# A change to a kernel

A Trainium2 kernel in raw Bass. Each change is traced through the code before it is run; then its result is given, and at the end why.

## The inputs

From the reference program:

~~~python
kernel_name = 'mk_seq_postln_d1_jaxref_r8_b83ff8'
~~~

The reference program's inputs, by name, type and shape:

~~~text
L0_attn_x: float32 [16, 256, 128]
L0_attn_Wq: float32 [128, 128]
L0_attn_bq: float32 [128]
L0_attn_Wk: float32 [128, 128]
L0_attn_bk: float32 [128]
L0_attn_Wv: float32 [128, 128]
L0_attn_bv: float32 [128]
L0_attn_Wo: float32 [128, 128]
L0_attn_bo: float32 [128]
L0_attn_head_mask: float32 [16]
L0_ffn_Wfc_s: float32 [128, 512]
L0_ffn_bfc_s: float32 [512]
L0_ffn_Wproj_s: float32 [512, 128]
L0_ffn_bproj_s: float32 [128]
L0_ffn_Wr: float32 [128, 8]
L0_ffn_Wfc: float32 [8, 128, 512]
L0_ffn_bfc: float32 [8, 512]
L0_ffn_Wproj: float32 [8, 512, 128]
L0_ffn_bproj: float32 [8, 128]
~~~

## The kernel

This version passes the check below. Parts that the changes do not touch are left out, as marked.

~~~python
from contextlib import ExitStack
import concourse.bass as bass
from concourse import mybir
F32 = mybir.dt.float32
BF16 = mybir.dt.bfloat16
F16 = mybir.dt.float16
ACT = mybir.ActivationFunctionType
ALU = mybir.AluOpType
AX_X = mybir.AxisListType.X
P = 128
D = 128
HEADS = 16
DH = D // HEADS
BATCHES = 16
SEQ = 256
TOKENS = BATCHES * SEQ
TILES = SEQ // P
HALF = HEADS // 2
PAIRS = HEADS // 2
QUADS = HEADS // 4
EPS = 1e-5
SCORE_SCALE = float(DH) ** -0.5
TERMS = 3
BAND = 32
BANDS = P // BAND
IN_BAND = HEADS // BANDS
# ... lines 27 to 36 stand in the diff
class Batch:
    def __init__(self, n):
        self.n = n
        self.par = n % 2
        self.half = n // 2
    def exists(self):
        return 0 <= self.n < BATCHES
def ring_order():
    at = {("q", 0): 0, ("k", 0): 1}
    for t in range(STEPS):
        for p in range(PAIRS):
            if Batch(t - 2).exists():
                at["pair", t - 2, p] = len(at)
            if p == Q_AT and Batch(t + 1).exists():
                at["q", t + 1] = len(at)
            if p == K_AT and Batch(t + 1).exists():
                at["k", t + 1] = len(at)
            if p == TURN_AT and turned_in(t) is not None:
                at["turned", turned_in(t)] = len(at)
            if p == LOGIT_AT and turned_in(t) is not None:
                at["logits", turned_in(t)] = len(at)
            if p == LOGIT_AT and t in COUNT_STEPS:
                at["counts", COUNT_STEPS[t]] = len(at)
    return at
def turned_in(t):
    g = (t - 6) // 2
    return g if t % 2 == 0 and 0 <= g < TURNED_EARLY else None
def halved_in(t):
    return turned_in(t + 1)
def run_steps(step):
    for t in range(STEPS):
        step(t)
def build_attention(nc, a):
    ctx = ExitStack()
    with ctx:
        def sb(name, shape, dt=F32):
            return ctx.enter_context(nc.sbuf_tensor(name, shape, dt))
        def ps(name, shape, dt=F32):
            return ctx.enter_context(nc.psum_tensor(name, shape, dt))
        def sem(name):
            return ctx.enter_context(nc.semaphore(name))
        qk_rows = nc.dram_tensor("qk_rows", [2, 2 * TERMS, DH, HEADS, SEQ], F16, kind="Internal").ap()
        wq = sb("wq", [D, D])
        wk = sb("wk", [D, D])
        wv = sb("wv", [D, D])
        wo = sb("wo", [D, D])
        wo_masked = sb("wo_masked", [D, D])
        bq = sb("bq", [D, 1])
        bk = sb("bk", [D, 1])
        bv = sb("bv", [D, 1])
        mask_col = sb("mask_col", [D, 1])
        bo_row = sb("bo_row", [P, D])
        bv_masked = sb("bv_masked", [D, P])
        out_bias = sb("out_bias", [P, D])
        ident = sb("ident", [P, P])
        ident16 = sb("ident16", [P, P], F16)
        minus_half = sb("minus_half", [P, TILES])
        warm = sb("warm", [P, TILES])
        blank = sb("blank", [P, 2 * SEQ], F16)
        x_t = sb("x_t", [D, 3, SEQ])
        x_in = sb("x_in", [P, 2, TILES, D])
        xb = sb("xb", [P, TILES, D])
        z = sb("z", [P, TILES, D])
        qk = sb("qk", [D, 2, SEQ])
        qk_parts = sb("qk_parts", [D, 2, 2, 2, SEQ], F16)
        qk_stack = sb("qk_stack", [P, 2, 2, IN_BAND, SEQ], F16)
        q_stack, k_stack = qk_stack[:, :, 0], qk_stack[:, :, 1]
        v_aug = sb("v_aug", [P, 2, TILES, HEADS, 32])
        row_max = sb("row_max", [P, HEADS, TILES])
        max_scaled = sb("max_scaled", [P, 2, HALF * TILES])
        max_parts = sb("max_parts", [P, 2, MAX_PARTS, HALF * TILES], F16)
        max_t = sb("max_t", [MAX_PARTS * HALF * TILES, 2, P], F16)
        probs = sb("probs", [P, PROBS, 2, TILES, SEQ])
        av = sb("av", [P, 2, SEQ])
        sum_inv = sb("sum_inv", [P, 2 * HEADS])
        heads_out = sb("heads_out", [P, TILES, D])
        heads_t = sb("heads_t", [D, SEQ])
        stats = sb("stats", [P, TILES, 6])
        mean_var = sb("mean_var", [P, TILES, 2])
        var_eps = sb("var_eps", [P, TILES])
# ... lines 117 to 127 left out
        place = ring_order()
        def ring(key):
            return ring_ps[:, place[key] % 2]
        def ring16(key):
            return ring(key)[:, 0].rearrange("p t q -> p (t q)").bitcast(F16)
        def filled(key):
            return place[key] + 1
# ... lines 135 to 237 left out
        def _(pool):
# ... lines 239 to 303 left out
            def step(t):
# ... lines 305 to 311 left out
                placer.send(PLACED.get(t, (0, 0))[0])
# ... lines 313 to 320 left out
                placer.send(PLACED.get(t, (0, 0))[1])
            run_steps(step)
        @block.scalar
        def _(act):
# ... lines 325 to 383 left out
            def step(t):
# ... lines 385 to 416 left out
                if t in COUNT_STEPS:
                    share_gap(nc, act, a, COUNT_STEPS[t])
# ... lines 419 to 424 left out
                if t in COUNT_STEPS:
                    take_counts(COUNT_STEPS[t])
                if late.exists():
                    exp_pair(late, 7)
            act.wait_ge(consts_made, 2)
            nc.scalar.activation(warm[:], minus_half[:], ACT.Exp).then_inc(warmed, 1)
            act.wait_ge(qk_weights_in, 64)
            evacuate("q", Batch(0), bq)
            evacuate("k", Batch(0), bk)
            run_steps(step)
        @block.vector
        def _(dve):
            nc.vector.memset(blank[:], 0.0).then_inc(blank_made, 1)
            nc.vector.memset(k_stack, MAX_UNIT).then_inc(k_cleared, 1)
            nc.vector.memset(v_aug[:], 0.0).then_inc(bv_made, 1)
            dve.wait_ge(bv_made, 1)
            for s in range(2):
                nc.vector.memset(v_aug[:, :, :, s * HALF:(s + 1) * HALF, 16 * s + DH:16 * s + DH + 1], 1.0).then_inc(bv_made, 1)
            dve.wait_ge(weights_in, 64)
            nc.vector.tensor_tensor(bv_masked[:], bv[:].to_broadcast([D, P]), mask_col[:].to_broadcast([D, P]), ALU.mult)\
              .then_inc(bv_made, 1)
            nc.vector.tensor_tensor(wo_masked[:], wo[:], mask_col[:].to_broadcast([D, D]), ALU.mult).then_inc(bv_made, 1)
            dve.wait_ge(bias_ps, 1)
            dve.wait_ge(bcast_in, 16)
            nc.vector.tensor_tensor(out_bias[:], bias_sum, bo_row[:], ALU.add).then_inc(bias_made, 1)
            def largest(b, h):
                dve.wait_ge(scores_ready, HEADS * b.n + h + 1)
                if h % HALF == 0 and b.n >= 1:
                    dve.wait_ge(max_split, (2 * b.n + h // HALF - 1) * 3)
                nc.vector.tensor_reduce(row_max[:, h], s1_ps[:, h % 2], AX_X, ALU.max, negate=True).then_inc(max_done, 1)
            blocks = misc_ps[:].rearrange("p (n r) -> p n r", r=16)
            def invert_sums(b):
                dve.wait_ge(av_turned, b.n + 1)
                if b.n >= 1:
                    dve.wait_ge(heads_turned, b.n)
                nc.vector.reciprocal(sum_inv[:].unsqueeze(2), blocks[:, :, DH:DH + 1]).then_inc(normalised, 1)
            def normalise(b):
                dve.wait_ge(normalised, 2 * b.n + 1)
                nc.vector.tensor_tensor(heads_out[:].rearrange("p t (h d) -> p (t h) d", d=DH), blocks[:, :, 0:DH],
                                        sum_inv[:].unsqueeze(2).to_broadcast([P, 2 * HEADS, DH]), ALU.mult)\
                  .then_inc(normalised, 1)
            def add_residual(b):
                dve.wait_ge(y_ready, b.n + 1)
                if b.n >= 1:
                    dve.wait_ge(x1_made, 2 * b.n)
                dve.wait_ge(xb_made, b.n + 1)
                nc.vector.tensor_tensor(z[:], half_ps.rearrange("p (t d) -> p t d", d=D), xb[:], ALU.add).then_inc(z_made, 1)
            def take_stats(b):
                dve.wait_ge(z_made, b.n + 1)
                for t in range(TILES):
                    nc.vector.bn_stats(stats[:, t], z[:, t]).then_inc(stats_done, 1)
            def take_mean(b):
                dve.wait_ge(stats_done, 4 * b.n + 2)
                if b.n >= 1:
                    dve.wait_ge(x1_made, 2 * b.n)
                for t in range(TILES):
                    nc.vector.bn_aggr(mean_var[:, t], stats[:, t]).then_inc(stats_done, 1)
            router = Router(nc, dve, a)
            def logits_taken(c):
                dve.wait_ge(ring_emptied, emptied(("logits", SHARES[c][1] // GROUP - 1)))
            def counts_taken(c):
                dve.wait_ge(ring_emptied, emptied(("counts", c)))
            def halve(g):
                dve.wait_ge(x1_made, 4 * g + 4)
                cut_rows(nc, dve, a, g)
            def step(t):
                now, last, gone = Batch(t - 1), Batch(t - 3), Batch(t - 4)
                if now.exists():
                    largest(now, 0)
                    largest(now, 1)
                if gone.exists():
                    add_residual(gone)
                if now.exists():
                    largest(now, 2)
                if gone.exists():
                    take_stats(gone)
                if now.exists():
                    largest(now, 3)
                if gone.exists():
                    take_mean(gone)
                if t == 3:
                    router.split()
# ... lines 507 to 513 stand in the diff
                    for h in range(4, 8):
# ... lines 515 to 521 stand in the diff
                    invert_sums(last)
                    normalise(last)
                if now.exists():
                    for h in range(8, 12):
# ... lines 526 to 532 stand in the diff
                    halve(halved_in(t))
# ... lines 534 to 546 stand in the diff
            def make_bias_sum():
                pe.wait_ge(bv_made, 5)
                pe.wait_ge(weights_in, 64)
                nc.tensor.matmul(bias_sum, bv_masked[:], wo[:], start=True, stop=True).then_inc(bias_ps, 1)
                pe.wait_ge(consts_made, 4)
            begun = [0]
            def begin(key):
                assert place[key] == begun[0]
                if begun[0] >= 2:
                    pe.wait_ge(ring_emptied, begun[0] - 1)
                begun[0] += 1
            def keep_clock(times):
                if begun[0] >= 2:
                    pe.wait_ge(ring_emptied, begun[0] - 1)
                for _ in range(times):
                    nc.tensor.matmul(ring_ps[:, begun[0] % 2, 1].rearrange("p t q -> p (t q)"), blank[:, 0:P], blank[:],
                                     start=True, stop=True)
            def band_of(stack, b, h, rows):
                lo = h // IN_BAND * BAND
                return stack[lo:lo + rows, b.par, h % IN_BAND]
            def wait_for_scores(b, h):
                if h % HALF == 0:
                    pe.wait_ge(stacks_in[b.par][h // HALF], 32 * (b.half + 1))
                if b.n >= 1 or h >= 2:
                    pe.wait_ge(max_done, HEADS * b.n + h - 1)
            def scores(b, h, t):
                mm = nc.tensor.matmul(s1_ps[:, h % 2, t], band_of(q_stack, b, h, TERM_ROWS)[:, t * P:(t + 1) * P],
                                      band_of(k_stack, b, h, TERM_ROWS), start=True, stop=True)
                if t == TILES - 1:
                    mm.then_inc(scores_ready, 1)
            def wait_for_shifted(b, n):
                p = n // 2
                if b.n == 0 and n == 0:
                    keep_clock(14)
                if n % HALF == 0:
                    pe.wait_ge(max_in[n // HALF], 32 * (b.n + 1))
                if n % 2 == 0:
                    begin(("pair", b.n, p))
            def shifted_scores(b, n, t):
                p, h, rows = n // 2, n ^ 4, TERM_ROWS + MAX_PARTS
                mm = nc.tensor.matmul(ring(("pair", b.n, p))[:, n % 2, t], band_of(k_stack, b, h, rows)[:, t * P:(t + 1) * P],
                                      band_of(q_stack, b, h, rows), start=True, stop=True)
                if n % 2 and t == TILES - 1:
                    mm.then_inc(ring_filled, 1)
            def quad(b, n):
                g = n ^ 1
                r, s = g // 2, g % 2
                pe.wait_ge(ring_emptied, emptied(("pair", b.n, 2 * n + 1)))
                if n == 0:
                    pe.wait_ge(v_evacuated, 2 * b.n + 2)
                    if b.n >= 1:
                        pe.wait_ge(av_evacuated, b.n)
                    else:
                        pe.wait_ge(bias_made, 1)
                for t in range(TILES):
                    for j in range(4):
                        mm = nc.tensor.matmul(av_ps[32 * j:32 * j + 32, r], v_aug[:, b.par, t, s * HALF + r * 4 + j],
                                              probs[:, (PAIRS * b.n + 2 * n + j // 2) % PROBS, j % 2, t], start=(s == 1 and t == 0),
                                              stop=(s == 0 and t == 1))
                mm.then_inc(quad_done, 1)
            def turn_max(b, half):
                pe.wait_ge(max_split, (2 * b.n + half) * 3 + 3)
                nc.tensor.transpose(turned_max, max_parts[:, half].rearrange("p r n -> p (r n)"), ident16[:])\
                  .then_inc(max_turned, 1)
            def project(which, b, w):
                key = (which, b.n)
                begin(key)
                if which == "q":
                    pe.wait_ge(xt_in[b.n % 3], 16 * (b.n // 3 + 1))
                nc.tensor.matmul(ring(key)[:, 0, 0], w[:], x_t[:, b.n % 3], start=True, stop=True).then_inc(ring_filled, 1)
            def project_v(b):
                for t in range(TILES):
                    mm = nc.tensor.matmul(half_ps[:, t * D:(t + 1) * D], x_t[:, b.n % 3, t * P:(t + 1) * P], wv[:],
                                          start=True, stop=True)
                mm.then_inc(v_projected, 1)
            def turn_av(b):
                pe.wait_ge(av_evacuated, b.n + 1)
                for t in range(TILES):
                    for r in range(2):
                        mm = nc.tensor.transpose(misc_ps[:, (t * 2 + r) * P:(t * 2 + r + 1) * P],
# ... lines 627 to 652 left out
            def step(t):
                ahead, new, now, late, last, gone = (Batch(t - back) for back in range(-1, 5))
                for p in range(PAIRS):
# ... lines 656 to 683 left out
                                pe.wait_ge(max_evacuated, 2 * late.n + 1)
                            turn_max(late, 1)
                    if p == 2 and now.exists():
                        if now.n == 0:
                            pe.wait_ge(weights_in, 64)
                        if late.exists():
                            pe.wait_ge(max_evacuated, 2 * late.n + 2)
                        project_v(now)
                        if not last.exists():
                            keep_clock(2)
                    if p == TURN_AT and turned_in(t) is not None:
                        turn(turned_in(t))
                    if p == 3:
                        if ahead.exists():
                            project("k", ahead, wk)
                        if not now.exists() and last.exists():
                            keep_clock(4)
                        if last.exists():
                            if now.exists():
                                pe.wait_ge(v_evacuated, 2 * now.n + 2)
                            elif late.exists():
                                pe.wait_ge(max_evacuated, 2 * late.n + 2)
                            else:
                                pe.wait_ge(z_made, gone.n + 1)
                            turn_av(last)
                        elif now.exists():
                            keep_clock(2)
                    if p == 4 and late.exists():
                        quad(late, 0)
                    elif p == 4 and now.exists():
                        keep_clock(3)
                    if p == 5:
                        if late.exists():
                            quad(late, 1)
                        elif now.exists():
                            keep_clock(3)
                        if now.exists():
                            if last.exists():
                                pe.wait_ge(normalised, 2 * last.n + 2)
                            else:
                                pe.wait_ge(v_evacuated, 2 * now.n + 2)
                            turn_max(now, 0)
                    if p == 6:
                        if last.exists():
                            if now.exists():
                                pe.wait_ge(max_evacuated, 2 * now.n + 1)
                            if not now.exists():
                                keep_clock(4)
                            turn_heads(last)
                        elif now.exists():
                            keep_clock(2)
                    if p == LOGIT_AT and turned_in(t) is not None:
                        find_logits(turned_in(t))
                    if p == LOGIT_AT and t in COUNT_STEPS:
                        count(COUNT_STEPS[t])
                    if p == 7:
                        if late.exists():
                            quad(late, 2)
                        elif now.exists():
                            keep_clock(3)
            pe.wait_ge(qk_weights_in, 64)
            project("q", Batch(0), wq)
            project("k", Batch(0), wk)
            make_bias_sum()
            pe.wait_ge(blank_made, 1)
            keep_clock(20)
            run_steps(step)
I32 = mybir.dt.int32
U32 = mybir.dt.uint32
EXPERTS = 8
SHARED = EXPERTS
ALL = EXPERTS + 1
HIDDEN = 512
CHUNKS = HIDDEN // P
FC, PROJ = 0, HIDDEN
BOTH = HIDDEN + CHUNKS * D
TOP = 2
TOKEN_TILES = TOKENS // P
GROUP = 4
GROUPS = TOKEN_TILES // GROUP
# ... lines 764 to 770 stand in the diff
ROW = D + 2
ROW16 = 2 * ROW
TABLE_LEN = -(-(SLOT_BLOCKS + 4) // 4) * 4
STAGES = 3
FIRST_CAST, FIRST_SPLIT = 3, 4
GATE, DEST = D, D + 1
NOWHERE = 1 << 20
# ... lines 778 to 784 stand in the diff
class Tile:
    def __init__(self, u, c, back, count):
        self.n = u * 4 + (c - back)
        self.buf = (c - back) % 4
        self.count = count
        self.fixed = isinstance(u, int)
    def exists(self):
        return not self.fixed or 0 <= self.n < self.count
    def since(self, n):
        return not self.fixed or self.n >= n
def run_tiles(step, steps):
    for s in range(steps):
        step(s // 4, s % 4)
def make_moe_buffers(nc, a, ctx):
    def sb(name, shape, dt=F32):
        return ctx.enter_context(nc.sbuf_tensor(name, shape, dt))
    a["x1_all"] = sb("x1_all", [P, TOKEN_TILES, D])
    a["rows1"] = sb("rows1", [P, TOKEN_TILES, ROW])
    a["rows2"] = sb("rows2", [P, TOKEN_TILES, ROW])
    a["w16"] = sb("w16", [P, 2, ALL, BOTH], F16)
    a["b16"] = sb("b16", [P, ALL + 1, P], F16)
    a["b_units_in"] = sb("b_units", [P, ALL, CHUNKS])
    a["wr16"] = sb("wr16", [D, 2, EXPERTS], F16)
    a["pick"] = sb("pick", [P, CHUNKS, P], F16)
    a["ident_h"] = sb("ident_h", [P, P], F16)
    a["before"] = sb("before", [P, P], BF16)
    a["ones16"] = sb("ones16", [P, P], BF16)
    a["counting"] = sb("counting", [P, TABLE_LEN], I32)
    a["number"] = sb("number", [P, TABLE_LEN])
    a["from_end"] = sb("from_end", [P, EXPERTS])
    a["block_start"] = sb("block_start", [P, MOST_BLOCKS])
    a["ones8"] = sb("ones8", [P, EXPERTS])
    a["not_first"] = [sb(f"not_first{c}", [P, EXPERTS, hi - lo]) for c, (lo, hi) in enumerate(SHARES)]
    a["w_router"] = sb("w_router", [D, EXPERTS])
    a["logits"] = sb("logits", [P, TOKEN_TILES, EXPERTS])
    a["hot"] = sb("hot", [P, TOP, TOKEN_TILES, EXPERTS])
    a["chosen"] = sb("chosen", [P, TOKEN_TILES, EXPERTS], BF16)
    a["gap"] = sb("gap", [P, TOKEN_TILES])
    a["exp_gap"] = sb("exp_gap", [P, TOKEN_TILES])
    a["in_tile"] = sb("in_tile", [P, COUNTS])
    a["ahead_of"] = sb("ahead_of", [P, COUNTS])
    a["slot_at"] = sb("slot_at", [P, TOP, TOKEN_TILES], U32)
    a["passing"] = sb("passing", [P, len(SHARES), EXPERTS])
    for name, width in (("taken", EXPERTS), ("blocks", EXPERTS), ("shift", EXPERTS), ("end", EXPERTS), ("free", 1)):
        a[name] = sb(name, [P, len(SHARES) + 1, width])
    most = max(hi - lo for lo, hi in SHARES)
    a["rest"] = sb("rest", [P, most, EXPERTS])
    a["best"] = sb("best", [P, TOP, most])
    a["score"] = sb("score", [P, most, EXPERTS])
    a["first"] = sb("first", [P, most])
    a["gate1"] = sb("gate1", [P, most])
    a["up_to"] = sb("up_to", [P, COUNTS])
    a["base2"] = sb("base2", [P, COUNTS])
    a["rank"] = sb("rank", [P, most, EXPERTS])
    a["over"] = sb("over", [P, most, EXPERTS])
    a["full"] = sb("full", [P, EXPERTS, MOST_BLOCKS])
    for name in ("extra", "fresh", "delta", "base", "some", "more"):
        a[name] = sb(name, [P, EXPERTS])
    for name in ("gap_made", "gap_exp", "chosen_made", "counts_copied", "slots_known", "routed", "router_split",
                 "weights_high", "weights_low", "biases_in", "units_in", "state_made"):
        a[name] = ctx.enter_context(nc.semaphore(name))
    a["weights_in"] = [ctx.enter_context(nc.semaphore(f"weights_in_{k}")) for k in range(STAGES)]
    a["rows_copied"] = [ctx.enter_context(nc.semaphore(f"rows_copied{c}")) for c in range(len(SHARES))]
    a["router_in"] = ctx.enter_context(nc.semaphore("router_in"))
    a["routing_consts"] = ctx.enter_context(nc.semaphore("routing_consts"))
    a["empty_row"] = sb("empty_row", [P, ROW])
    a["slots"] = nc.dram_tensor("slots", [SLOT_TILES * P, ROW], F32, kind="Internal").ap()
    a["results"] = nc.dram_tensor("results", [TOP * TOKENS, D], F32, kind="Internal").ap()
    a["empty_made"] = ctx.enter_context(nc.semaphore("empty_made"))
    a["x16"] = sb("x16", [D, TOKEN_TILES, 2, P], F16)
    for name in ("x_high", "x_low"):
        a[name] = ctx.enter_context(nc.semaphore(name))
    a["rows_placed"] = ctx.enter_context(nc.semaphore("rows_placed"))
    a["slots_emptied"] = [ctx.enter_context(nc.semaphore(f"slots_emptied{k}")) for k in range(2)]
def load_for_moe(sp, a, w_stage, b32, t):
    if t == 0:
        sp.dma_start(a["w_router"][:], a["w_r"]).then_inc(a["router_in"], 16)
    if t == 1:
        sp.dma_start(a["b_units_in"][:], a["b_units"]).then_inc(a["units_in"], 16)
        sp.wait_ge(a["routing_consts"], 2)
        for row in (0, 32):
            sp.dma_start(b32[row:row + CHUNKS, ALL], a["b_fc_shared"].rearrange("(c m) -> c m", m=P)).then_inc(a["biases_in"], 16)
            sp.dma_start(b32[row:row + 1, 0:ALL], a["b_proj"].unsqueeze(0)).then_inc(a["biases_in"], 16)
    e = t - FIRST_LOADED
    if 0 <= e < ALL:
        if e >= STAGES:
            sp.wait_ge(a["weights_low"], 2 * (e - STAGES + 2))
        sp.dma_start(w_stage[:, e % STAGES, FC:FC + HIDDEN], a["w_fc"][:, e]).then_inc(a["weights_in"][e % STAGES], 16)
        sp.dma_start(w_stage[:, e % STAGES, PROJ:BOTH], a["w_proj"][:, e]).then_inc(a["weights_in"][e % STAGES], 16)
    lo = (t - FIRST_EMPTIED) * EMPTY_TILES
    if 0 <= lo < SLOT_TILES:
        if lo == 0:
            sp.wait_ge(a["empty_made"], 2)
        hi = min(SLOT_TILES, lo + EMPTY_TILES)
        sp.dma_start(a["slots"][lo * P:hi * P].rearrange("(s p) r -> p s r", p=P),
                     a["empty_row"][:].unsqueeze(1).to_broadcast([P, hi - lo, ROW]))\
          .then_inc(a["slots_emptied"][int(lo >= FIRST_TILES)], 16)
def copy_rows(sp, a, g):
    tiles = slice(g * GROUP, (g + 1) * GROUP)
    sp.wait_ge(a["x_low"], g + 1)
    sp.dma_start(a["rows2"][:, tiles, 0:D], a["rows1"][:, tiles, 0:D]).then_inc(a["rows_copied"][share_of(g * GROUP)], 16)
def share_of(tile):
    return [c for c, (lo, hi) in enumerate(SHARES) if lo <= tile < hi][0]
def make_routing_constants(nc, pool, a, b32):
    ident_h, before, ones16, pick, not_first, counting, number, from_end, block_start, rows1, rows2 = (
        a[k] for k in ("ident_h", "before", "ones16", "pick", "not_first", "counting", "number", "from_end",
                       "block_start", "rows1", "rows2"))
    routing_consts = a["routing_consts"]
    nc.gpsimd.memset(ident_h[:], 0.0).then_inc(routing_consts, 1)
    nc.gpsimd.memset(b32[:], 0.0).then_inc(routing_consts, 1)
    pool.wait_ge(routing_consts, 2)
    nc.gpsimd.affine_select(out=ident_h[:], in_=ident_h[:], compare_op=ALU.not_equal, fill=1.0, base=0,
                            pattern=[[-1, P]], channel_multiplier=1).then_inc(routing_consts, 1)
    nc.gpsimd.memset(before[:], 1.0).then_inc(routing_consts, 1)
    nc.gpsimd.memset(ones16[:], 1.0).then_inc(routing_consts, 1)
    nc.gpsimd.memset(pick[:], 0.0).then_inc(routing_consts, 1)
    for flags in not_first:
        nc.gpsimd.memset(flags[:], 1.0).then_inc(routing_consts, 1)
    nc.gpsimd.memset(a["ones8"][:], 1.0).then_inc(routing_consts, 1)
    nc.gpsimd.iota(counting[:], pattern=[[1, TABLE_LEN]], base=0, channel_multiplier=0).then_inc(routing_consts, 1)
    nc.gpsimd.iota(rows1[:].bitcast(I32)[:, :, DEST:DEST + 1], pattern=[[TOP, TOKEN_TILES], [0, 1]], base=0,
# ... lines 906 to 912 stand in the diff
        nc.gpsimd.memset(flags[:, :, 0:1], 0.0).then_inc(routing_consts, 1)
    nc.gpsimd.tensor_copy(number[:], counting[:]).then_inc(routing_consts, 1)
# ... lines 915 to 921 stand in the diff
      .then_inc(routing_consts, 1)
def cut_rows(nc, dve, a, g):
    tiles = slice(g * GROUP, (g + 1) * GROUP)
    parts = a["rows1"][:].bitcast(F16)
    nc.vector.tensor_scalar(parts[:, tiles, 0:D], a["x1_all"][:, tiles], X_UNIT, 1.0, ALU.mult, ALU.mult)\
      .then_inc(a["x_high"], 1)
    dve.wait_ge(a["x_high"], g + 1)
    nc.vector.scalar_tensor_tensor(out=parts[:, tiles, D:2 * D], in0=a["x1_all"][:, tiles], scalar=X_UNIT,
                                   in1=parts[:, tiles, 0:D], op0=ALU.mult, op1=ALU.subtract).then_inc(a["x_low"], 1)
def turn_rows(nc, pe, a, turned, g):
    parts = a["rows1"][:].bitcast(F16)
    pe.wait_ge(a["routing_consts"], ROUTING_CONSTS)
    pe.wait_ge(a["x_low"], g + 1)
    for k in range(GROUP):
        for part in range(2):
            mm = nc.tensor.transpose(turned[:, (2 * k + part) * P:(2 * k + part + 1) * P],
                                     parts[:, g * GROUP + k, part * D:(part + 1) * D], a["ident_h"][:])
    return mm
def group_logits(nc, pe, a, to, g):
    x16, wr16 = a["x16"], a["wr16"]
    pe.wait_ge(a["router_split"], 2)
    for k in range(GROUP):
        n = g * GROUP + k
        of = to[:, k * EXPERTS:(k + 1) * EXPERTS]
        nc.tensor.matmul(of, x16[:, n, 0], wr16[:, 0], start=True, stop=False)
        nc.tensor.matmul(of, x16[:, n, 0], wr16[:, 1], start=False, stop=False)
        mm = nc.tensor.matmul(of, x16[:, n, 1], wr16[:, 0], start=False, stop=True)
    return mm
def share_counts(nc, pe, a, c, ahead_ps, total_ps):
    lo, hi = SHARES[c]
    used, width = a["chosen"][:, lo:hi].rearrange("p t e -> p (t e)"), (hi - lo) * EXPERTS
    pe.wait_ge(a["chosen_made"], c + 1)
    nc.tensor.matmul(ahead_ps[:, 0:width], a["before"][:], used, start=True, stop=True)
    return nc.tensor.matmul(total_ps[:, 0:width], a["ones16"][:], used, start=True, stop=True)
def share_gap(nc, act, a, c):
    tiles = slice(*SHARES[c])
    act.wait_ge(a["gap_made"], c + 1)
    nc.scalar.activation(a["exp_gap"][:, tiles], a["gap"][:, tiles], ACT.Exp, scale=1.0 / UNIT).then_inc(a["gap_exp"], 1)
def take_share_counts(nc, a, c, ahead_ps, total_ps):
    lo, hi = SHARES[c]
    width = (hi - lo) * EXPERTS
    nc.scalar.activation(a["in_tile"][:, 0:width].rearrange("p (e t) -> p t e", e=EXPERTS),
                         total_ps[:, 0:width].rearrange("p (t e) -> p t e", e=EXPERTS), ACT.Copy).then_inc(a["counts_copied"], 1)
    return nc.scalar.activation(a["ahead_of"][:, 0:width], ahead_ps[:, 0:width], ACT.Copy)
class Router:
    def __init__(self, nc, dve, a):
        self.nc, self.dve, self.a = nc, dve, a
    def then(self, instruction, signal=None):
        a = self.a
        instruction.then_inc(a["routed"], 1)
        a["routed_so_far"] = a.get("routed_so_far", 0) + 1
        self.dve.wait_ge(a["routed"], a["routed_so_far"])
        if signal is not None:
            self.dve.sem_inc(signal, 1)
    def split(self):
        nc, dve, a, then = self.nc, self.dve, self.a, self.then
        dve.wait_ge(a["router_split"], 1)
        nc.vector.scalar_tensor_tensor(out=a["wr16"][:, 1], in0=a["w_router"][:], scalar=W_UNIT, in1=a["wr16"][:, 0], op0=ALU.mult,
                                       op1=ALU.subtract).then_inc(a["router_split"], 1)
        dve.wait_ge(a["routing_consts"], ROUTING_CONSTS)
        for name in ("taken", "blocks", "shift", "end", "free"):
            then(nc.vector.memset(a[name][:, 0], 0.0))
    def pick(self, c, k):
        nc, a, then = self.nc, self.a, self.then
        tiles, n = slice(*SHARES[c]), SHARES[c][1] - SHARES[c][0]
        TE = [P, n, EXPERTS]
        hot, best, score, first = a["hot"], a["best"][:, :, 0:n], a["score"][:, 0:n], a["first"][:, 0:n]
        of = a["logits"][:, tiles] if k == 0 else a["rest"][:, 0:n]
        if k == 1:
            then(nc.vector.scalar_tensor_tensor(out=of, in0=hot[:, 0, tiles], scalar=FAR_BELOW, in1=a["logits"][:, tiles],
                                                op0=ALU.mult, op1=ALU.add))
        then(nc.vector.tensor_reduce(best[:, k], of, AX_X, ALU.max))
        if k == 1:
            then(nc.vector.tensor_tensor(a["gap"][:, tiles], best[:, 1], best[:, 0], ALU.subtract), a["gap_made"])
        then(nc.vector.tensor_tensor(score, of, best[:, k].unsqueeze(2).to_broadcast(TE), ALU.is_equal))
        then(nc.vector.tensor_tensor(score, score, a["from_end"][:].unsqueeze(1).to_broadcast(TE), ALU.mult))
        then(nc.vector.tensor_reduce(first, score, AX_X, ALU.max))
        then(nc.vector.tensor_tensor(hot[:, k, tiles], score, first.unsqueeze(2).to_broadcast(TE), ALU.is_equal))
        if k == 1:
            then(nc.vector.tensor_tensor(a["chosen"][:, tiles], hot[:, 0, tiles], hot[:, 1, tiles], ALU.add), a["chosen_made"])
    def gate(self, c):
        nc, dve, a, then = self.nc, self.dve, self.a, self.then
        tiles, n = slice(*SHARES[c]), SHARES[c][1] - SHARES[c][0]
# ... lines 1005 to 1010 left out
    def reserve(self, c):
        nc, dve, a, then = self.nc, self.dve, self.a, self.then
        n = SHARES[c][1] - SHARES[c][0]
        width = n * EXPERTS
        up_to, extra, fresh, delta = a["up_to"], a["extra"], a["fresh"], a["delta"]
        passing, base = a["passing"][:, c], a["base"][:]
        dve.wait_ge(a["counts_copied"], c + 1)
        then(nc.vector.tensor_tensor_scan(up_to[:, 0:width], a["not_first"][c][:].rearrange("p e t -> p (e t)"),
                                          a["in_tile"][:, 0:width], 0.0, ALU.mult, ALU.add))
        up_to = up_to[:, 0:width].rearrange("p (e t) -> p e t", e=EXPERTS)
        then(nc.vector.tensor_tensor(a["taken"][:, c + 1].unsqueeze(2), a["taken"][:, c].unsqueeze(2), up_to[:, :, n - 1:n], ALU.add))
        then(nc.vector.tensor_tensor(a["full"][:], a["taken"][:, c + 1].unsqueeze(2).to_broadcast([P, EXPERTS, MOST_BLOCKS]),
                                     a["block_start"][:].unsqueeze(1).to_broadcast([P, EXPERTS, MOST_BLOCKS]), ALU.is_gt))
        then(nc.vector.tensor_reduce(a["blocks"][:, c + 1], a["full"][:], AX_X, ALU.add))
        then(nc.vector.tensor_tensor(extra[:], a["blocks"][:, c + 1], a["blocks"][:, c], ALU.subtract))
        then(nc.vector.tensor_tensor_scan(fresh[:], a["ones8"][:], extra[:], 0.0, ALU.mult, ALU.add))
        then(nc.vector.tensor_tensor(passing, fresh[:], a["free"][:, c].to_broadcast([P, EXPERTS]), ALU.add))
        then(nc.vector.tensor_tensor(fresh[:], passing, extra[:], ALU.subtract))
        then(nc.vector.scalar_tensor_tensor(out=delta[:], in0=fresh[:], scalar=float(BLOCK), in1=a["end"][:, c], op0=ALU.mult,
                                            op1=ALU.subtract))
        then(nc.vector.tensor_tensor(base, a["taken"][:, c], a["shift"][:, c], ALU.add))
    def rank(self, c):
        nc, a, then = self.nc, self.a, self.then
        n = SHARES[c][1] - SHARES[c][0]
        width, TE, ET = n * EXPERTS, [P, n, EXPERTS], [P, EXPERTS, n]
        in_tile, up_to, base2 = (a[k][:, 0:width].rearrange("p (e t) -> p e t", e=EXPERTS) for k in ("in_tile", "up_to", "base2"))
        ahead_of = a["ahead_of"][:, 0:width].rearrange("p (t e) -> p t e", e=EXPERTS)
        rank, over = a["rank"][:, 0:n], a["over"][:, 0:n]
        then(nc.vector.tensor_tensor(base2, up_to, in_tile, ALU.subtract))
        then(nc.vector.tensor_tensor(base2, base2, a["base"][:].unsqueeze(2).to_broadcast(ET), ALU.add))
        then(nc.vector.tensor_tensor(rank, ahead_of, base2.rearrange("p e t -> p t e"), ALU.add))
        then(nc.vector.tensor_tensor(over, rank, a["end"][:, c].unsqueeze(1).to_broadcast(TE), ALU.is_ge))
        then(nc.vector.tensor_tensor(over, over, a["delta"][:].unsqueeze(1).to_broadcast(TE), ALU.mult))
        then(nc.vector.tensor_tensor(rank, rank, over, ALU.add))
    def place(self, c, k):
        nc, a, then = self.nc, self.a, self.then
        tiles, n = slice(*SHARES[c]), SHARES[c][1] - SHARES[c][0]
        rank, over, slot = a["rank"][:, 0:n], a["over"][:, 0:n], a["first"][:, 0:n]
        then(nc.vector.tensor_tensor(over, rank, a["hot"][:, k, tiles], ALU.mult))
        then(nc.vector.tensor_reduce(slot, over, AX_X, ALU.add))
        then(nc.vector.tensor_copy(a["slot_at"][:, k, tiles], slot), a["slots_known"])
    def move_on(self, c):
        nc, a, then = self.nc, self.a, self.then
        some, more = a["some"], a["more"]
        then(nc.vector.tensor_scalar(some[:], a["extra"][:], 1.0, None, ALU.min))
        then(nc.vector.tensor_tensor(more[:], some[:], a["delta"][:], ALU.mult))
        then(nc.vector.tensor_tensor(a["shift"][:, c + 1], a["shift"][:, c], more[:], ALU.add))
        then(nc.vector.scalar_tensor_tensor(out=more[:], in0=a["passing"][:, c], scalar=float(BLOCK), in1=some[:], op0=ALU.mult,
                                            op1=ALU.mult))
        then(nc.vector.tensor_tensor(a["end"][:, c + 1], a["end"][:, c], more[:], ALU.max))
        then(nc.vector.tensor_copy(a["free"][:, c + 1], a["passing"][:, c, EXPERTS - 1:EXPERTS]))
class Placer:
    def __init__(self, nc, pool, a):
        self.nc, self.pool, self.a = nc, pool, a
    def send(self, rows):
        nc, pool, a = self.nc, self.pool, self.a
        for _ in range(rows):
            n = a["sent_so_far"] = a.get("sent_so_far", -1) + 1
            c = [c for c, (lo, hi) in enumerate(SHARES) if TOP * lo <= n < TOP * hi][0]
            lo, hi = SHARES[c]
            k, tile = (n - TOP * lo) // (hi - lo), lo + (n - TOP * lo) % (hi - lo)
            if tile == lo:
                pool.wait_ge(a["slots_known"], TOP * c + k + 1)
                if k == 0 and c < 2:
                    first, rest = FIRST_TILES // EMPTY_TILES, -(-SLOT_TILES // EMPTY_TILES)
# ... lines 1076 to 1116 left out
def share_and_place(nc, a, x1_all, w16, b16, pick, x16, expert_of):
    ctx = ExitStack()
    with ctx:
        def sb(name, shape, dt=F32):
            return ctx.enter_context(nc.sbuf_tensor(name, shape, dt))
        def ps(name, shape, dt=F32):
            return ctx.enter_context(nc.psum_tensor(name, shape, dt))
        def sem(name):
            return ctx.enter_context(nc.semaphore(name))
        LAG, OUT = 2, 2
        LAST_GROUP, LAST_SHARE = GROUPS - 1, len(SHARES) - 1
# ... lines 1128 to 1130 left out
        passed = sb("passed", [1, TABLE_LEN, len(SHARES) * EXPERTS])
# ... lines 1132 to 1138 left out
        rows_turned, turned_taken, logits_ready, logits_taken, counts_ready, counts_taken = (
            sem("rows_turned"), sem("turned_taken_c"), sem("logits_ready"), sem("logits_taken"), sem("counts_ready"),
            sem("counts_taken"))
# ... lines 1142 to 1149 left out
        def _(sp):
            copy_rows(sp, a, LAST_GROUP)
            for c, (lo, hi) in enumerate(SHARES):
                sp.wait_ge(a["rows_copied"][c], 16 * (hi - lo) // GROUP)
        @block.gpsimd
        def _(pool):
            placer = Placer(nc, pool, a)
            placer.send(TOP * TOKEN_TILES - sum(map(sum, PLACED.values())))
# ... lines 1158 to 1188 left out
        def _(act):
# ... lines 1190 to 1210 left out
            take_share_counts(nc, a, LAST_SHARE, ahead_ps, total_ps).then_inc(counts_taken, 1)
# ... lines 1212 to 1214 left out
        def _(dve):
            router = Router(nc, dve, a)
            then = router.then
# ... lines 1218 to 1227 left out
            def make_table():
                WIDE = [1, TABLE_LEN, len(SHARES) * EXPERTS]
# ... lines 1230 to 1244 left out
            router.pick(LAST_SHARE, 0)
            router.pick(LAST_SHARE, 1)
            low(2)
            add(0)
            router.gate(LAST_SHARE)
            low(3)
            dve.wait_ge(counts_taken, 1)
            router.reserve(LAST_SHARE)
            add(1)
            router.rank(LAST_SHARE)
            low(4)
            router.place(LAST_SHARE, 0)
            add(2)
            router.place(LAST_SHARE, 1)
# ... lines 1259 to 1264 left out
def routed_experts(nc, a, w16, b16, pick, ident_h, expert_of, b_units):
    ctx = ExitStack()
    with ctx:
        def sb(name, shape, dt=F32):
            return ctx.enter_context(nc.sbuf_tensor(name, shape, dt))
        def ps(name, shape, dt=F32):
            return ctx.enter_context(nc.psum_tensor(name, shape, dt))
        def sem(name):
            return ctx.enter_context(nc.semaphore(name))
# ... lines 1274 to 1443 left out
def add_and_normalise(nc, a, x1_all):
    ctx = ExitStack()
    with ctx:
        def sb(name, shape, dt=F32):
            return ctx.enter_context(nc.sbuf_tensor(name, shape, dt))
        def sem(name):
            return ctx.enter_context(nc.semaphore(name))
# ... lines 1451 to 1578 left out
~~~

## The check

Each version is built for the chip and then run in the instruction-level simulator with its race detector on. The run must end, and the outputs must be finite and agree with the reference within bounds. A version can fail by a data race, a semaphore race, a deadlock, NaN or inf, wrong values, a read of memory that it has not written, or a refusal by the build. The simulator fills memory that was never written with NaN and refuses most reads of bytes that still belong to an earlier tile.

## Change 1, to the kernel above

~~~diff
--- before.py
+++ after.py
@@ -27,10 +27,10 @@
 TERM_ROWS = TERMS * DH
 MAX_PARTS = 2
 MAX_UNIT = 256.0
-SHARES = ((0, 12), (12, 24), (24, 32))
-COUNT_STEPS = {11: 0, 17: 1}
+SHARES = ((0, 16), (16, 32))
+COUNT_STEPS = {13: 0}
 TURNED_EARLY = 7
-PLACED = {12: (0, 2), 13: (2, 2), 14: (2, 2), 15: (2, 2), 16: (2, 2), 17: (2, 4), 18: (4, 4), 19: (4, 4)}
+PLACED = {14: (0, 2), 15: (2, 2), 16: (2, 2), 17: (2, 4), 18: (4, 4), 19: (4, 2)}
 STEPS = BATCHES + 4
 PROBS = 6
 Q_AT, K_AT, TURN_AT, LOGIT_AT = 0, 3, 2, 6
@@ -507,7 +507,7 @@
                 if t in COUNT_STEPS:
                     logits_taken(COUNT_STEPS[t])
                     router.pick(COUNT_STEPS[t], 0)
-                if t == 12:
+                if t == 14:
                     counts_taken(0)
                     router.reserve(0)
                 if now.exists():
@@ -515,7 +515,7 @@
                         largest(now, h)
                 if t in COUNT_STEPS:
                     router.pick(COUNT_STEPS[t], 1)
-                if t == 12:
+                if t == 14:
                     router.rank(0)
                     router.place(0, 0)
                 if last.exists():
@@ -526,7 +526,7 @@
                         largest(now, h)
                 if t in COUNT_STEPS:
                     router.gate(COUNT_STEPS[t])
-                if t == 12:
+                if t == 14:
                     router.place(0, 1)
                     router.move_on(0)
                 if halved_in(t) is not None:
@@ -534,13 +534,6 @@
                 if now.exists():
                     for h in range(12, HEADS):
                         largest(now, h)
-                if t == 17:
-                    counts_taken(1)
-                    router.reserve(1)
-                    router.rank(1)
-                    router.place(1, 0)
-                    router.place(1, 1)
-                    router.move_on(1)
             run_steps(step)
         @block.tensor
         def _(pe):
@@ -764,7 +757,7 @@
 EARLY_PLACED = 1
 EMPTY_TILES = 6
 FIRST_EMPTIED, FIRST_LOADED = 3, 2
-FIRST_TILES = 42
+FIRST_TILES = 48
 BLOCK = 2 * P
 SLOT_BLOCKS = TOP * TOKENS // BLOCK + EXPERTS - 1
 SLOT_TILES = 2 * SLOT_BLOCKS
@@ -778,7 +771,7 @@
 X_UNIT = 64.0
 W_UNIT = 2048.0
 UNIT = X_UNIT * W_UNIT
-ROUTING_CONSTS = 22
+ROUTING_CONSTS = 20
 COUNTS = EXPERTS * max(hi - lo for lo, hi in SHARES)
 MOST_BLOCKS = TOKENS // BLOCK
 FAR_BELOW = -3.0e38
@@ -906,7 +899,7 @@
                    channel_multiplier=TOP * TOKEN_TILES).then_inc(routing_consts, 1)
     nc.gpsimd.iota(rows2[:].bitcast(I32)[:, :, DEST:DEST + 1], pattern=[[TOP, TOKEN_TILES], [0, 1]], base=1,
                    channel_multiplier=TOP * TOKEN_TILES).then_inc(routing_consts, 1)
-    pool.wait_ge(routing_consts, 13)
+    pool.wait_ge(routing_consts, 12)
     nc.gpsimd.affine_select(out=before[:], in_=before[:], compare_op=ALU.is_gt, fill=0.0, base=0,
                             pattern=[[1, P]], channel_multiplier=-1).then_inc(routing_consts, 1)
     for flags in not_first:
@@ -915,7 +908,7 @@
     for n, row in enumerate((0, 32)):
         nc.gpsimd.affine_select(out=pick[:], in_=pick[:], compare_op=ALU.not_equal, fill=X_UNIT, base=-row,
                                 pattern=[[-1, CHUNKS], [0, P]], channel_multiplier=1).then_inc(routing_consts, 1)
-        pool.wait_ge(routing_consts, 19 + n)
+        pool.wait_ge(routing_consts, 17 + n)
     nc.gpsimd.tensor_scalar(from_end[:], number[:, 0:EXPERTS], -1.0, float(EXPERTS), ALU.mult, ALU.add)\
       .then_inc(routing_consts, 1)
     nc.gpsimd.tensor_scalar(block_start[:], number[:, 0:MOST_BLOCKS], float(BLOCK), 0.0, ALU.mult, ALU.add)\
~~~

### Trace

1. Hunks in order.
   - `SHARES` goes from three shares (12, 12, 8 tiles) to two of 16. `COUNT_STEPS` becomes `{13: 0}`. `PLACED` starts at step 14.
   - Four VectorE hunks move `reserve`, `rank`, `place`, `move_on` of share 0 from step 12 to 14 and delete the step 17 block for share 1.
   - `FIRST_TILES` goes 42 to 48, which splits the `slots_emptied` semaphores differently.
   - `ROUTING_CONSTS` goes 22 to 20, with inner waits 13 to 12 and `19 + n` to `17 + n`.
   - Through `SHARES`, the sizes of `COUNTS`, `not_first`, `passing`, `taken`, `rest`, `score`, `rank` and the `rows_copied` list also change.

2. Are the logits of share 0 all present at step 13? `turned_in` gives g = (t - 6) // 2 on even t, so groups 0, 1, 2, 3 come at steps 6, 8, 10, 12. Share 0 holds tiles 0 to 15, which are groups 0 to 3. `logits_taken(0)` waits for `("logits", 16 // 4 - 1)`, group 3, placed at step 12, p = 6. The key exists in `ring_order`, one step before the wait.

3. Does the ring order still agree with issue order? `ring_order` adds `("counts", 0)` at p = `LOGIT_AT` of step 13, and TensorE calls `count(COUNT_STEPS[t])` at the same p under the same test. The former entry at step 17 disappears from both. ScalarE's `take_counts` stands under `if t in COUNT_STEPS` as well. The assertion `place[key] == begun[0]` sees one list on both sides; the body of `count` is left out.

4. Could step 13 deadlock?
   - VectorE runs `pick(0, 0)`, `largest(now, 4..7)` with now = Batch 12, then `pick(0, 1)`, whose last instruction signals `chosen_made` = 1. `share_counts` waits `chosen_made >= 1` on TensorE at p = 6.
   - `pick(0, 1)` needs only the logits and the local buffers, and it precedes `invert_sums(last)`.
   - `gate(0)` needs `gap_exp`, from ScalarE's `share_gap`, which waits `gap_made >= 1`, signalled early in `pick(0, 1)`.
   - The order is `gap_made`, Exp, gate, and chosen, count, copy. No edge returns, as far as the printed lines show; the lines issuing scores inside TensorE's step are left out.

5. Step 14: `counts_taken(0)` waits for the emptying of `("counts", 0)`, which ScalarE does at step 13, and `reserve(0)` waits `counts_copied >= 1`, incremented by the same evacuation. `delta` and `base` come from `reserve(0)`, `rank(0)` follows, then `place(0, 0)` signals `slots_known` = 1, `place(0, 1)` gives 2, and `move_on(0)` writes index 1 of `shift`, `end`, `free`. Each instruction goes through `then`, which waits for its own completion count, so the same-engine read-after-write hazard that the Trainium skill (VectorE: DVE Perf Modes) warns of is covered.

6. Who now handles share 1? The deleted block held `counts_taken(1)`, `reserve(1)`, `rank(1)`, two `place` calls and `move_on(1)`. `LAST_SHARE` is now `len(SHARES) - 1` = 1, and `share_and_place` calls `pick`, `gate`, `reserve`, `rank`, `place` with it. `reserve(1)` waits `counts_copied >= 2`: one increment from share 0, one from `take_share_counts(..., LAST_SHARE, ...)`. It reads `taken[:, 1]` and `blocks[:, 1]`, written by `reserve(0)`, and `free[:, 1]`, `end[:, 1]`, `shift[:, 1]`, written by `move_on(0)`. All exist before the read.

7. Groups 4, 5, 6 of share 1 have logits written at steps 14, 16, 18, in the attention block, and group 7 later. Formerly VectorE waited in that block for group 5, and only group 6 crossed into the next stage. Does dropping the wait leave groups 4 and 5 unordered? ScalarE completes in FIFO order, so whatever wait covers group 6 or 7 by ScalarE also covers these earlier ones. The waits before `router.pick(LAST_SHARE, 0)` are in the left-out lines, so that edge is not itself visible.

8. Constants count by hand. `ident_h` 1, `b32` 2, select 3, `before` 4, `ones16` 5, `pick` 6, two `not_first` memsets 7 and 8, `ones8` 9, `counting` 10, `rows1` 11, `rows2` 12: the wait for 12 is exact. Then `before` select 13, two column memsets 14 and 15, `number` 16, `pick` selects 17 and 18, awaited as 17 and 18, `from_end` 19, `block_start` 20. `ROUTING_CONSTS = 20` equals the final value.

9. Placement counts. `PLACED` sums to 2 + 4 + 4 + 6 + 8 + 6 = 30, within the 32 sends of share 0. The remainder is 64 - 30 = 34, which `share_and_place` computes itself. Send 0 waits `slots_known >= 1` at step 14 in the second half. Send 16, at step 18, is tile 0 of k = 1 and waits 2. Sends 30 and 31 finish share 0 in the later stage, and send 32 waits 3, met by `place(1, 0)`; send 48 waits 4. No send precedes its slots.

10. Can rows of share 0 land in blocks not yet emptied? Share 0 has 4096 choices. With 8 experts the blocks of 256 number at most floor((4096 + 8 × 255) / 256) = 23, so 46 slot tiles, below `FIRST_TILES` = 48. Emptying pieces lo = 0, 6, ..., 42 go to semaphore 0 at steps 3 to 10, eight DMAs, and 48 // 6 = 8. Pieces 48 to 72 give five on semaphore 1 at steps 11 to 15, and `rest` is 13, so 13 - 8 = 5. Emptying of tiles 48 and up overlaps placement at steps 14 and 15 but reaches other rows. The scatter's own destination and its waits are left out.

11. `rows_copied[0]` gets groups 0 to 3, 4 × 16 = 64, and the printed wait is 16 × 16 // 4 = 64. `rows_copied[1]` gets groups 4 to 7, with group 7 from `copy_rows(sp, a, LAST_GROUP)`, also 64. Group 3 is cut at step 11, so the second-choice sends of step 18 have time, and no wait exceeds its supply.

12. Shapes. `COUNTS` = 8 × 16 = 128; `in_tile`, `ahead_of`, `up_to`, `base2` and the `most` buffers follow it. The count matmuls write 128 fp32 columns, 512 bytes, inside one 2 KiB bank. In the last stage the width rises from 64 to 128; the declarations of `ahead_ps` and `total_ps` there are left out, so their fit is not visible. `not_first` holds two flags of 8 × 16, and `not_first[c]` matches the scan width. SBUF grows by roughly 1 KiB in the long-lived buffers while `passed` shrinks; this is small.

13. Does `make_table` still hold the right number of shares? Its printed width is `len(SHARES) * EXPERTS`, derived. `low(2..4)` and `add(0..2)` have bodies left out, so whether `add` indexes shares cannot be told. In the earlier code `add(0)` is called before `reserve(LAST_SHARE)`, which does not settle it.

14. Weighing: every printed constant tied to the share count or share size was moved consistently, and step, ring and semaphore values agree. The riskiest new access is the scatter of share 0 into `slots` while later pieces are still being emptied, closed by `FIRST_TILES = 48` against at most 46 tiles. What remains is the unseen last-stage PSUM width and the helper calls. A pass is forecast.

Verdict before the run: it passes the check (chance of passing: 86 in 100).

### Result

The version passed the check. It also gave the right result on a Trainium2 chip.

## Why change 1 passed

A near version deadlocked:

~~~text
DeadlockException: Deadlock detected!
simulate(): machine quiescent with 24 timeline(s) still parked — deadlock:
  core 0 I-1147: parked on SemWait { wait: SyncWait { sync_type: semaphore, id: 142, ant_name: Some("qk_split"), wait_mode: sem_ge_imm, wait_value: Some(4), wait_reg: None }, receive_overhead_ns: 8 }
  core 0 I-1943: parked on SemWait { wait: SyncWait { sync_type: semaphore, id: 149, ant_name: Some("scores_ready"), wait_mode: sem_ge_imm, wait_value: Some(9), wait_reg: None }, receive_overhead_ns: 7 }
[cut]
~~~

From that version to this one:

~~~diff
--- before.py
+++ after.py
@@ -772,5 +772,5 @@
 W_UNIT = 2048.0
 UNIT = X_UNIT * W_UNIT
-ROUTING_CONSTS = 22
+ROUTING_CONSTS = 20
 COUNTS = EXPERTS * max(hi - lo for lo, hi in SHARES)
 MOST_BLOCKS = TOKENS // BLOCK
@@ -900,5 +900,5 @@
     nc.gpsimd.iota(rows2[:].bitcast(I32)[:, :, DEST:DEST + 1], pattern=[[TOP, TOKEN_TILES], [0, 1]], base=1,
                    channel_multiplier=TOP * TOKEN_TILES).then_inc(routing_consts, 1)
-    pool.wait_ge(routing_consts, 13)
+    pool.wait_ge(routing_consts, 12)
     nc.gpsimd.affine_select(out=before[:], in_=before[:], compare_op=ALU.is_gt, fill=0.0, base=0,
                             pattern=[[1, P]], channel_multiplier=-1).then_inc(routing_consts, 1)
@@ -909,5 +909,5 @@
         nc.gpsimd.affine_select(out=pick[:], in_=pick[:], compare_op=ALU.not_equal, fill=X_UNIT, base=-row,
                                 pattern=[[-1, CHUNKS], [0, P]], channel_multiplier=1).then_inc(routing_consts, 1)
-        pool.wait_ge(routing_consts, 19 + n)
+        pool.wait_ge(routing_consts, 17 + n)
     nc.gpsimd.tensor_scalar(from_end[:], number[:, 0:EXPERTS], -1.0, float(EXPERTS), ALU.mult, ALU.add)\
       .then_inc(routing_consts, 1)
~~~

The change drops `SHARES` from three entries to two, and both `for flags in not_first:` loops issue one memset per share. The total of `routing_consts` therefore falls by two.

Recounted with two shares: 12 increments precede the first changed wait, 13 to 16 come before the `pick` selects, which give 17 and 18, and the last two give 19 and 20. `pool.wait_ge(routing_consts, 12)`, `17 + n` and `ROUTING_CONSTS = 20` match exactly.

The near version kept 13, `19 + n` and 22. Its Pool waits for 13 with 12 increments issued, and the thirteenth is behind that wait on the same queue, so Pool stops for ever. Had it passed, 19 after 17 and the final 22 of 20 would also be unreachable. The printed part of the message names waits on `qk_split` and `scores_ready`, not `routing_consts`; these are likely downstream of the stopped Pool, and the link runs through lines left out.

The rule comes from the code: a wait must not exceed the increments that can come before it. With three shares, 13, 19, 20 and 22 were exact.

The trace in hindsight. Step 8 decided it: the count of 12, 17, 18 and 20, recounted, is right. 

Step 14 named the scatter into `slots` as the riskiest access, while the near version broke at the counts of step 8. The bound of 46 slot tiles against 48 in step 10 holds on recount, but no run shows a smaller `FIRST_TILES` failing: not run.

Steps 3, 4, 5, 7, 10, 12 and 13 rested partly on left-out lines: the bodies of `count`, `gate`, `take_counts` and `add`, the last-stage waits, the scatter's waits and the PSUM declarations. The pass, with a right result on the chip, settles the PSUM width and `add` doubts for this input; it does not show the unseen waits.

To carry over. When a change alters the length of a list that a loop turns into semaphore increments, recount every literal wait on that semaphore, including waits on the incrementing queue itself, where one count too many stops the queue.
